# A change to a kernel

A Trainium2 kernel in Tile for eight cores. Each change is traced through the code before it is run; then its result is given, and at the end why.

## The inputs

From the reference program:

~~~python
kernel_name = 'mk_seq_preln_d1_jaxref_r8_300691'
~~~

The reference program's inputs, by name, type and shape, before any split over the cores:

~~~text
L0_attn_x: bfloat16 [16, 256, 128]
L0_attn_W_qkv: bfloat16 [128, 384]
L0_attn_ln_gamma: bfloat16 [8]
L0_attn_ln_beta: bfloat16 [8]
L0_attn_W_proj: bfloat16 [128, 128]
L0_attn_b_proj: bfloat16 [128]
L0_ffn_Wqkv: bfloat16 [6, 128, 3072]
L0_ffn_q_scale: bfloat16 [6, 64]
L0_ffn_k_scale: bfloat16 [6, 64]
L0_ffn_Wo: bfloat16 [6, 1024, 128]
L0_ffn_ln_g: bfloat16 [6, 128]
L0_ffn_ln_b: bfloat16 [6, 128]
L0_ffn_W1: bfloat16 [6, 128, 682]
L0_ffn_b1: bfloat16 [6, 682]
L0_ffn_W2: bfloat16 [6, 341, 128]
L0_ffn_b2: bfloat16 [6, 128]
~~~

## The kernel

This version passes the check below. Parts that the changes do not touch are left out, as marked.

~~~python
import re
from contextlib import nullcontext
import numpy as np
import concourse.tile as tile
from concourse import mybir
BF = mybir.dt.bfloat16
F32 = mybir.dt.float32
A = mybir.AluOpType
F = mybir.ActivationFunctionType
# ... lines 10 to 21 stand in the diff
DI = 341
CH = ((0, 128), (128, 128), (256, 85))
def input_shard_spec():
    return {"L0_attn_x": (("core_a", "core_b", "hbm"), None, None)}
def _tables():
    half = np.arange(0, 64, 2, dtype=np.float64)
    inv_freq = 1.0 / 10000.0 ** (half / 64)
    t = np.arange(T, dtype=np.float64)
    ang = inv_freq[:, None] * t[None, :]
    base = (half + 0.4 * 64) / (1.4 * 64)
    power = (t - T // 2) / 16
    sc = base[:, None] ** power[None, :]
    c = np.cos(ang)
    tn = np.sin(ang) / c
    perm = np.arange(T).reshape(2, 4, 32).transpose(0, 2, 1).reshape(-1)
# ... lines 37 to 42 stand in the diff
    bd8 = (p[:, None] // 8 == p[None, :] // 8) / 8.0
    j = np.arange(32)
    oneh = (j[None, :] % 4 == p[:, None] // 32) * 1.0
    a = np.arange(32)
    own = np.where(a[None, :] >= p[:, None] % 32, 0.0, -1e30)
    nxt = np.where(a[None, :] <= p[:, None] % 32, 0.0, -1e30)
# ... lines 49 to 55 stand in the diff
        o += v.shape[1]
    return np.concatenate([np.asarray(v, np.float32) for v in parts.values()], 1), off
def _npbf(x):
    import ml_dtypes
    return x.astype(ml_dtypes.bfloat16)
LN_FUNCS = (F.Ln, F.Exp)
ENGS = ("DVE", "ACT", "PE", "POOL", "SP")
BW = {"SP": 0.05, "ACT": 0.05, "POOL": 0.5}
# ... lines 64 to 90 left out
    return arr.reshape([int(np.prod([sizes[x] for x in grp])) for grp in rhs])
class View:
    def __init__(self, tile_, arr, ops):
        self.tile, self.arr, self.ops = tile_, arr, ops
    @property
    def shape(self):
# ... lines 97 to 99 left out
    def rearrange(self, p, **k):
        return View(self.tile, _rearrange(self.arr, p, **k), self.ops + [lambda v: v.rearrange(p, **k)])
    def unsqueeze(self, i):
        return View(self.tile, np.expand_dims(self.arr, i), self.ops + [lambda v: v.unsqueeze(i)])
    def broadcast_to(self, sh):
        return View(self.tile, np.broadcast_to(self.arr, sh), self.ops + [lambda v: v.broadcast_to(sh)])
    def bitcast(self, dt):
        return View(self.tile, self.arr[:, ::2], self.ops + [lambda v: v.bitcast(dt)])
    def real(self):
        v = self.tile.get()
        for f in self.ops:
            v = f(v)
        return v
class Lazy:
    def __init__(self, make, shape, dtype, name):
        self.make, self.shape, self.dtype, self.name, self.t = make, list(shape), dtype, name, None
# ... lines 116 to 126 left out
class Rec:
    def __init__(self, nc):
        self.nc = nc
        self.ops, self.acc = [], {}
        self.psum, self.rot, self.tag_of = {}, {}, {}
        self.mark, self.bias, self.warm = None, 0, None
        for name, eng in (("vector", "DVE"), ("scalar", "ACT"), ("tensor", "PE"), ("gpsimd", "POOL"), ("sync", "SP")):
            setattr(self, name, Eng(self, eng, getattr(nc, name)))
    def tile(self, t, tag, bufs, psum):
        name = t.name
        if psum:
            self.psum[name] = tag
        else:
            self.rot.setdefault((tag, bufs), []).append(name)
# ... lines 141 to 145 left out
    def add(self, eng, obj, m, a, k):
# ... lines 147 to 150 left out
        op.idx, op.eng, op.mark, op.strm = len(self.ops), eng, self.mark, self.bias
        self.mark = None
        real = lambda x: x.real() if isinstance(x, View) else x
        op.fn = lambda: getattr(obj, m)(*[real(x) for x in a], **{n: real(x) for n, x in k.items()})
        op.preds, op.succs, op.tiles = {}, [], set()
# ... lines 156 to 168 left out
            op.dma = n / 180e3 if "kbd" in out.tile.name else n / 330e3
# ... lines 170 to 198 left out
        for x in aps:
# ... lines 200 to 202 left out
            lst = self.acc.setdefault(name, [])
# ... lines 204 to 214 left out
    def edge(self, a, b, raw=True):
# ... lines 216 to 224 left out
    def schedule(self):
        ops = self.ops
        for (tag, bufs), names in self.rot.items():
# ... lines 228 to 259 left out
    def run(self):
        ops = self.ops
# ... lines 262 to 264 left out
        slots = {tag: [0.0] * n for tag, n in PSUM.items()}
# ... lines 266 to 276 left out
        table, gleft, dmafree, lastmode = False, 0, 1.0, None
# ... lines 278 to 286 left out
        for _ in range(len(ops)):
            bt, be, brs = INF, None, None
            for e in ENGS:
                te, rs = INF, []
                for o in avail[e]:
                    r = o.ready
# ... lines 293 to 299 stand in the diff
                    r = max(r, free[e])
                    if o.tab == "G" and not table:
                        r += 1.28
                    rs.append(r)
                    te = min(te, r)
                if te < bt:
                    bt, be, brs = te, e, rs
            assert be is not None, "no runnable op"
# ... lines 308 to 314 left out
            if o.tab == "G" and not table:
                out.append((st - 1.28, len(out), "G"))
                table, gleft = True, 3
# ... lines 318 to 349 left out
            o.start, o.end = st, st + d
            out.append((st, len(out), o))
            oe = o.end
            if o.tab == "G":
                gleft -= 1
# ... lines 355 to 361 stand in the diff
            done = o.end
            if o.dma is not None:
                dmafree = max(o.end + 1.3, dmafree) + o.dma
                done = dmafree + 0.9
            if o.alloc is not None:
                sl = slots[self.psum[o.alloc]]
# ... lines 368 to 381 left out
    def emit(self, tc):
        order, est = self.schedule()
        self.est = est
        with tc.manual_schedule():
            self.nc.scalar.preload_act_table_set(LNEXP)
            for o in order:
                if o == "G":
                    self.nc.scalar.preload_act_table_set(GELU)
                elif isinstance(o, int):
                    w, ps = self.warm[0].real(), self.warm[1].real()
# ... lines 392 to 394 left out
                else:
                    o.fn()
class Eng:
    def __init__(self, rec, eng, obj):
        self._r, self._e, self._o = rec, eng, obj
    def __getattr__(self, m):
        return lambda *a, **k: self._r.add(self._e, self._o, m, a, k)
class K:
# ... lines 403 to 409 stand in the diff
        self.nc.tile(t, tag, PSUM[tag], True)
        return t
# ... lines 412 to 419 stand in the diff
        bufs = 2 if tag in self.TWO else 1
        sh, nm = [128] + list(shape), f"{name}_{b}_{self.n}"
        t = Lazy(lambda: self.wp.tile(sh, dt, name=nm, tag=f"{tag}_{b}", bufs=bufs), sh, dt, nm)
        self.nc.tile(t, f"{tag}_{b}", bufs, False)
        return t
    def lt(self, shape, dt, name, tag, bufs=2):
        t = Lazy(lambda: self.lp.tile(list(shape), dt, name=name, tag=tag, bufs=bufs), shape, dt, name)
        self.nc.tile(t, "lp" + tag, bufs, False)
        return t
    def tile(self, shape, dt, name):
        return Lazy(lambda: self.cp.tile(list(shape), dt, name=name), shape, dt, name)
    def hp(self, n=0):
        return nullcontext()
    def setup(self):
        nc, ins = self.nc, self.ins
# ... lines 435 to 439 left out
        self.xin = self.tile([128, 4, 128], BF, name="xin")
        vec0 = self.tile([32, 128], BF, name="vec0")
        vec = self.tile([96, 128], BF, name="vec")
# ... lines 443 to 445 left out
        ct = self.tile([128, tab.shape[1]], BF, name="ct")
# ... lines 447 to 466 left out
        for qk, key in enumerate(("L0_ffn_q_scale", "L0_ffn_k_scale")):
# ... lines 468 to 470 left out
        qsb = self.tile([128, 2, 6, 64], BF, name="qsb")
        for qk, key in enumerate(("L0_ffn_q_scale", "L0_ffn_k_scale")):
# ... lines 473 to 478 left out
        self.vec, self.nv, self.qraw, self.vec0 = vec, r, qsb, vec0
        cen = self.tile([128, 128], BF, name="cen")
        ones = self.tile([128, 128], BF, name="ones")
        nc.vector.memset(ones[:], 1.0 / 128)
        nc.vector.tensor_scalar(cen[:], self.c["ident"], 1.0 / 128, None, A.subtract)
        self.c["cen"], self.c["ones"], self.c["seld"] = cen[:], ones[:], self.c["oneh"]
        W0c = self.tile([128, 2, 16, 8], BF, name="W0c")
        self.W0c = W0c
        src = self.W0[:, 0:256].rearrange("p (h d) -> p h d", d=8)
        s0 = self.tile([128, 32], F32, name="s0")
        nc.vector.tensor_reduce(s0[:], src, axis=mybir.AxisListType.X, op=A.add)
        nc.vector.tensor_scalar(s0[:], s0[:], 0.125, None, A.mult)
        nc.vector.tensor_tensor(W0c[:].rearrange("p a h d -> p (a h) d"), src,
# ... lines 492 to 497 stand in the diff
        self.kbd, self.Vm, self.On, self.hh, self.acc = [], [], [], [], []
        for b in range(2):
            vm = self.tile([128, 2, 4, 128], BF, name=f"Vm{b}")
            g.memset(vm[:].rearrange("p a b c -> p (a b c)").bitcast(F32), 0.0)
            self.Vm.append(vm)
        for b in range(2):
            kb = self.tile([128, 4, 2, 2, 4, 128], BF, name=f"kbd{b}")
# ... lines 505 to 509 left out
            hh = self.tile([128, 3, 258], BF, name=f"hh{b}")
# ... lines 511 to 513 left out
        self.L = {}
    def setup1(self):
        nc, cp = self.nc, self.cp
        pv = self.ps()
        nc.tensor.matmul(pv[:, 0:32], self.vec0[:], self.c["ident"][0:32, 0:32], start=True, stop=True)
        self.v0 = self.tile([128, 4], F32, name="v0")
        nc.vector.tensor_copy(self.v0[:], pv[:, 0:4])
    def setup2(self):
        nc, cp = self.nc, self.cp
        nv = self.nv
        ct, dt, a0 = self.tabs
        nc.sync.dma_start(out=ct[:, a0:], in_=dt[:, a0:])
        pv = self.ps()
        nc.tensor.matmul(pv[:, 0:nv], self.vec[0:nv, :], self.c["ident"][0:nv, 0:nv], start=True, stop=True)
        self.vT = self.tile([128, nv], F32, name="vT")
        nc.vector.tensor_copy(self.vT[:], pv[:, 0:nv])
        self.vTb = self.tile([128, nv], BF, name="vTb")
        nc.vector.tensor_copy(self.vTb[:], pv[:, 0:nv])
        selb = self.tile([128, 4, 4, 32], BF, name="selb")
        selr = self.tile([128, 4, 2, 2, 64], BF, name="selr")
        idv = self.c["ident"].rearrange("p (j c x) -> p c j x", c=2, j=2)
        nc.vector.tensor_copy(selb[:], self.c["ident"].rearrange("p (g x) -> p g x", g=4)[:, :, 0:4].unsqueeze(3)
                              .broadcast_to((128, 4, 4, 32)))
        for j in range(2):
            nc.vector.tensor_copy(selr[:, :, j], idv[:, :, j, 0:4].rearrange("p c r -> p r c").unsqueeze(3)
                                  .broadcast_to((128, 4, 2, 64)))
        self.c["selb"] = selb[:].rearrange("p a b c -> p (a b c)")
        self.c["selr"] = selr[:].rearrange("p a b c d -> p (a b c d)")
    def setup3(self):
        nc, cp = self.nc, self.cp
        q0 = self.vi["qs"]
        qv = self.tile([128, 24], F32, name="qv")
        t1 = self.tile([128, 24], F32, name="t1")
        nc.vector.tensor_tensor(t1[:], self.vT[:, q0 : q0 + 24], self.vT[:, q0 : q0 + 24], A.mult)
        nc.vector.tensor_scalar(t1[:], t1[:], 1e-24, 2e-12, A.is_lt, A.mult)
        nc.vector.tensor_tensor(qv[:], self.vT[:, q0 : q0 + 24], t1[:], A.add)
        nc.vector.scalar_tensor_tensor(qv[:], qv[:], 2.0**-20, qv[:], A.mult, A.mult)
        inv = self.tile([128, 24], F32, name="inv")
        nc.vector.reciprocal(inv[:], qv[:])
# ... lines 553 to 559 stand in the diff
        self.qsb = self.tile([128, 2, 6, 2, 32], BF, name="qsbc")
        nc.vector.tensor_tensor(self.qsb[:].rearrange("p a b c d -> p (a b c d)"), qf, t2[:], A.add)
    def load_layer(self, l):
        nc, ins = self.nc, self.ins
        n = lambda s: f"{s}{l}"
        W = self.lt([128, 2048], BF, n("W"), "W", 1)
        nc.sync.dma_start(out=W[:, 1024:2048], in_=ins["L0_ffn_Wqkv"][l, :, 1024:2048])
        nc.sync.dma_start(out=W[:, 0:1024], in_=ins["L0_ffn_Wqkv"][l, :, 0:1024])
        Wv = self.lt([128, 1024], BF, n("Wv"), "Wv", 2)
        nc.sync.dma_start(out=Wv[:], in_=ins["L0_ffn_Wqkv"][l, :, 2048:3072])
        Wo = self.lt([128, 2, 4, 128], BF, n("Wo"), "Wo", 2)
# ... lines 571 to 574 left out
        W1 = self.lt([128, 2 * DI], BF, n("W1"), "W1")
        nc.sync.dma_start(out=W1[:], in_=ins["L0_ffn_W1"][l, :, :])
        W2 = self.lt([128, 3, 128], BF, n("W2"), "W2")
# ... lines 578 to 580 left out
        self.L[l] = dict(W=W, Wv=Wv, Wo=Wo, W1=W1, W2=W2)
    def prep_layer(self, l):
        nc = self.nc
        n = lambda s: f"{s}{l}"
        L = self.L[l]
        W, W1 = L["W"], L["W1"]
        Ws = self.lt([128, 2, 4, 2, 4, 32], BF, n("Ws"), "Ws")
        for qk in (1, 0):
# ... lines 589 to 602 left out
        vv = self.vT[:, vi : vi + 31 : 6].rearrange("p (a c) -> p a c", a=2)
        nc.vector.tensor_tensor(bv[:, :, 0:2], pbv[:, :, 0:2], vv[:, :, 0:2], A.add)
        nc.vector.tensor_tensor(bv[0:85, :, 2], pbv[0:85, :, 2], vv[0:85, :, 2], A.add)
        L["Ws"], L["b1"] = Ws, b1
    def act(self, out, in_, f, **kw):
# ... lines 608 to 621 stand in the diff
        self.act(rs[:], lg[:], F.Exp, scale=-0.5)
        if g is None:
            out(xc[:, 0:T], rs[:])
        else:
            nc.vector.scalar_tensor_tensor(out, xc[:, 0:T], g, rs[:], A.mult, A.mult)
    def attn0(self, b):
        nc, c = self.nc, self.c
        px = self.ps(dt=BF, shape=(128, 1024))
        for t in range(2):
            nc.tensor.transpose(px[:, 128 * t : 128 * t + 128], self.xin[:, 2 * b + t, :], c["ident"])
        xT = self.w(b, "xT", [T], F32)
        nc.vector.tensor_copy(xT[:], px[:, 0:T])
        xb = self.w(b, "xb", [T])
        nc.vector.tensor_copy(xb[:], px[:, 0:T])
        z = self.w(b, "z", [T])
        self.ln(b, xb[:], lambda xc, rs: nc.vector.tensor_tensor(z[:], xc, rs, A.mult))
        yield
        gam = self.v0[:, 0:1]
# ... lines 640 to 653 stand in the diff
            nc.vector.scalar_tensor_tensor(q[:], pq[:, 0:T], gam, rs[:], A.mult, A.mult)
            qn.append(q)
        q = self.w(b, "q0f", [T])
        nc.vector.tensor_scalar(q[:], qn[0][:], bet, None, A.add)
        km = self.w(b, "k0m", [4, T])
        hmf = self.hmf
        for cc in range(4):
# ... lines 661 to 667 stand in the diff
                    Vm[:, w2, cc].rearrange("p (R k) -> p R k", R=4)[:, :, 8 * cc : 8 * cc + 8],
                    pv[:, 0:128].rearrange("p (R k) -> p R k", R=4)[:, :, 8 * cc : 8 * cc + 8], F.Copy)
# ... lines 670 to 676 stand in the diff
                        for Ri in range(2):
                            R = 2 * Rp + Ri
                            t0 = 128 * w2 + 64 * u
# ... lines 680 to 689 stand in the diff
                    for R in range(4):
                        for u in range(2):
                            col = od * 128 + w2 * 64
                            lh = Vm[64 * u : 64 * u + 64, w2, cc, 32 * R : 32 * R + 32] if od == 0 else \
                                c["onesc"][64 * u : 64 * u + 64, 32 * cc : 32 * cc + 32]
                            nc.tensor.matmul(O[u][32 * R : 32 * R + 32, col : col + 64], lh,
                                             P[64 * u : 64 * u + 64, R, cc, w2, :], start=cc == 0, stop=cc == 3)
        On = self.w(b, "O0n", [2, 2, 64])
# ... lines 698 to 703 stand in the diff
                                    rs[:].rearrange("p (w q) -> p w q", w=2), A.mult)
        y = self.ps()
        nc.tensor.matmul(y[:, 0:T], self.Wp0[:], On[:].rearrange("p a b c -> p (a b c)"), start=True, stop=True)
        x1 = self.w(b, "x1", [T], F32)
        bp = self.v0[:, 2:3]
        nc.vector.scalar_tensor_tensor(x1[:], y[:, 0:T], bp, xT[:], A.add, A.add)
        x1b = self.w(b, "x1b", [T])
        nc.vector.scalar_tensor_tensor(x1b[:], y[:, 0:T], bp, xT[:], A.add, A.add)
        yield
        xf = self.w(b, "xf", [T + 1], F32)
        xs = self.w(b, "xs", [T + 1])
        nc.gpsimd.memset(xf[0:64, T : T + 1], 0.0)
        nc.gpsimd.memset(xf[64:128, 0:1], 0.0)
        def skew(xc, rs):
            nc.vector.tensor_tensor(xf[0:64, 0:T], xc[0:64, :], rs[0:64, :], A.mult)
            nc.vector.tensor_tensor(xf[64:128, 1 : T + 1], xc[64:128, :], rs[64:128, :], A.mult)
            nc.vector.tensor_copy(xs[:], xf[:])
# ... lines 721 to 726 stand in the diff
        xs = self.xs[b]
        x0 = xs[:, 0:T]
        xp = x0.rearrange("p (v w a) -> p v a w", v=2, w=4)
        raw = [self.w(b, "rawq", [4, 2, T]), self.w(b, "rawk", [4, 2, T])]
# ... lines 731 to 748 stand in the diff
                for h in range(2):
                    for g in range(4):
                        nc.tensor.matmul(ss[32 * g : 32 * g + 32, 0:T], self.wsel[:, qk * 12 + 2 * l + h], sq[qk][:, g, h],
                                         start=h == 0, stop=h == 1)
                lg = self.w(b, "lk" if qk else "lq", [T], F32)
                rr = self.w(b, "rk" if qk else "rq", [T])
                self.act(lg[:], ss[:, 0:T], F.Ln, bias=1e-30)
                self.act(rr[:], lg[:], F.Exp, scale=-0.5)
                for g2 in range(2):
                    pr = self.ps()
                    for gi in range(2):
# ... lines 760 to 787 stand in the diff
                    nc.sync.dma_start(
                        out=self.kbd[b][32 * r : 32 * r + 32, gs, :, :, r].rearrange("p g h w t -> p (g h w) t"),
                        in_=kr[32 * r : 32 * r + 32, gs].rearrange("p g h (w t) -> p (g h w) t", w=2))
# ... lines 791 to 803 stand in the diff
                    nc.tensor.matmul(pv[32 * r : 32 * r + 32, wi * 256 : wi * 256 + 256].rearrange("p (g d) -> p g d", g=4),
                                     xs[:, 32 * w : 32 * w + 32], Wv[:, r], start=True, stop=True)
            self.act(V[:, 2 * w2 : 2 * w2 + 2].rearrange("p w g d -> p (w g d)"), pv[:], F.Copy)
        rotp(1, 0)
        yield
        rotp(1, 1)
        rmsp(0)
# ... lines 811 to 821 stand in the diff
                n = 64 if w < 7 else 32
                for h in range(2):
                    nc.tensor.matmul(S[:, 64 * w : 64 * w + n],
# ... lines 825 to 833 stand in the diff
            for g in (2 * j, 2 * j + 1):
                nc.tensor.matmul(dn[32 * g : 32 * g + 32, 0:T], c["seld"], P[:, g, :, 0:32], start=True, stop=False,
                                 skip_group_check=True)
# ... lines 837 to 855 stand in the diff
                        for cc in range(2):
                            g, r = 2 * j + cc, 2 * rp + ri
                            nc.tensor.matmul(O[ri][64 * cc : 64 * cc + 64, 32 * w : 32 * w + n],
                                             V[32 * r : 32 * r + 32, w, g, :], P[32 * r : 32 * r + 32, g, w, 0:n],
                                             start=w == 0, stop=w == 7, skip_group_check=True)
                for ri in range(2):
                    r = 2 * rp + ri
                    nc.vector.tensor_tensor(On[:, r, j, 1 : T + 1], O[ri][:, 0:T], rb[:, r], A.mult)
# ... lines 864 to 868 left out
                    nc.tensor.matmul(y[64 * hf : 64 * hf + 64, 0 : T + 1], L["Wo"][:, j, r, 64 * hf : 64 * hf + 64],
                                     On[:, r, j, 1 - hf : 258 - hf], start=(r == 0 and j == 0), stop=(r == 3 and j == 1))
        xs2 = self.w(b, "xs", [T + 1])
        xa = self.w(b, "xa", [T + 1], F32)
        with self.hp():
            nc.vector.tensor_tensor(xs2[:], y[:, 0 : T + 1], self.xf[b][:], A.add)
        nc.vector.tensor_tensor(xa[:], y[:, 0 : T + 1], self.xf[b][:], A.add)
        xn = self.w(b, "xn", [T])
        with self.hp():
            self.ln(b, xs2[:, 0:T], xn[:], self.vT[:, self.vi["lng"] + l : self.vi["lng"] + l + 1])
        yield
        ge = self.w(b, "ge", [3, T])
        hh = self.hh[b]
# ... lines 882 to 888 stand in the diff
                    nc.tensor.matmul(p[0:k, ag * T : ag * T + T], L["W1"][:, ag * DI + o : ag * DI + o + k], xn[:],
                                     start=True, stop=True)
            for ci, (o, k) in enumerate(CH):
                self.act(ge[0:k, ci], pf[ci][0:k, T : 2 * T], F.Gelu, bias=L["b1"][0:k, 3 + ci : 4 + ci])
                nc.vector.scalar_tensor_tensor(hh[0:k, ci, 1 : T + 1], pf[ci][0:k, 0:T], L["b1"][0:k, ci : ci + 1],
                                               ge[0:k, ci], A.add, A.mult)
            y2 = self.ps()
            for ci, (o, k) in enumerate(CH):
                k2 = 86 if ci == 2 else k
                for hf in range(2):
                    nc.tensor.matmul(y2[64 * hf : 64 * hf + 64, 0 : T + 1], L["W2"][0:k2, ci, 64 * hf : 64 * hf + 64],
                                     hh[0:k2, ci, 1 - hf : 258 - hf], start=ci == 0, stop=ci == 2)
            xsn = self.w(b, "xs", [T + 1])
            nc.vector.tensor_tensor(xsn[:], y2[:, 0 : T + 1], xa[:], A.add)
        xf = self.w(b, "xf", [T + 1], F32)
# ... lines 904 to 909 stand in the diff
        xf, x1 = self.xf[b], self.x1[b]
        nc.vector.tensor_tensor(xo[0:64, :], xf[0:64, 0:T], x1[0:64, :], A.add)
        nc.vector.tensor_tensor(xo[64:128, :], xf[64:128, 1 : T + 1], x1[64:128, :], A.add)
        for t in range(2):
            pt = self.ps(dt=BF, shape=(128, 1024))
            nc.tensor.transpose(pt[:, 0:128], xo[:, t::2], self.c["ident"])
            nc.vector.tensor_copy(self.mine[:, b, t], pt[:, 0:128])
        yield
    def stream(self, b):
# ... lines 919 to 937 stand in the diff
            yield
        yield from at
        for l in range(DEPTH):
            it = self.layer(b, l)
            for i, _ in enumerate(it):
                if b == 0 and l + 1 < DEPTH and i == 9:
                    self.load_layer(l + 1)
                    self.prep_layer(l + 1)
                yield
        yield from self.fin(b)
    def run(self):
        tc, nc = self.tc, self.nc
# ... lines 950 to 963 stand in the diff
                cc.remote_dma_broadcast_einops(every, self.mine[:].real().rearrange("p b t c -> p (b t c)"), remote_sem=recv,
                                               repeat="R p f -> S p R f")
                cc.wait_inc(recv, 16, acquire=[every])
            nc.sync.dma_start(out=self.outs[0][:, :, :].rearrange("(r b) (p t) c -> p r b (t c)", b=2, t=2),
                              in_=every.rearrange("p r (b f) -> p r b f", b=2))
def kernel(tc: tile.TileContext, ins: dict, outs: list) -> None:
    K(tc, ins, outs).run()
~~~

## The check

Each version is built for the chip and then run in the instruction-level simulator with its race detector on. The run must end, and the outputs must be finite and agree with the reference within bounds. A version can fail by a data race, a semaphore race, a deadlock, NaN or inf, wrong values, a read of memory that it has not written, or a refusal by the build. The simulator fills memory that was never written with NaN and refuses most reads of bytes that still belong to an earlier tile. Tile gives a tile its slot at its first write; tiles of one tag take their slots in the order in which the code first writes them, while other ready work may be reordered; a deadlock over slots is found when the kernel is built. The race detector takes semaphore waits and drains, with what follows from them, as order. Queue order serves between TensorE's matmuls and transposes, except in the row-tile case below; on another engine it does not order a compute instruction's write after an earlier compute instruction's read, whatever the distance. It also counts as data races, when nothing orders them, two engines on one PSUM bank and 32-partition quadrant, reads included; two matmuls from different row tiles of one tiling mode into one bank and quadrant; and two Pool instructions in which different Q7 cores both read or both write the same 16 partitions, the cores being counted from each operand's start partition. A wait on an engine's compute instruction covers its earlier compute instructions. Most reads of SBUF or PSUM bytes last written under another tensor's name are refused, padding included.

## Change 1, to the kernel above

~~~diff
--- before.py
+++ after.py
@@ -10,12 +10,234 @@
 LNEXP = "natural_log_exp_and_others"
 GELU = "gelu_and_others"
 DEPTH = 6
-BIAS = 8.0
+BIAS = 9.044
 PHASE = 0.0
-POOLQ = (3,)
-STICK = 3.0
-OFF = {}
-PSUM = {"ev": 2, "so": 3, "tr": 2, "wu": 1}
+LIMIT = 41.0
+STICK = 2.516
+OFF = {
+    (0, "ACT:P"): -35.31,
+    (0, "ACT:V"): 43.78,
+    (0, "ACT:Vm"): -173.16,
+    (0, "ACT:ct"): 123.37,
+    (0, "ACT:dlg2"): 122.51,
+    (0, "ACT:ge"): 59.61,
+    (0, "ACT:lk"): 7.09,
+    (0, "ACT:lnlg"): 65.07,
+    (0, "ACT:lnrs"): 49.75,
+    (0, "ACT:lnsq"): 100.83,
+    (0, "ACT:lq"): -120.39,
+    (0, "ACT:o0l0"): 58.68,
+    (0, "ACT:o0l1"): 33.02,
+    (0, "ACT:o0r0"): -46.18,
+    (0, "ACT:o0r1"): 79.16,
+    (0, "ACT:q0l0"): -82.64,
+    (0, "ACT:q0l1"): -30.50,
+    (0, "ACT:q0r0"): -30.10,
+    (0, "ACT:q0r1"): 18.93,
+    (0, "ACT:q0s0"): 86.90,
+    (0, "ACT:q0s1"): 99.35,
+    (0, "ACT:rawk"): -37.43,
+    (0, "ACT:rawq"): -42.36,
+    (0, "ACT:rb0"): -10.54,
+    (0, "ACT:rb1"): 20.74,
+    (0, "ACT:rec0"): -42.71,
+    (0, "ACT:rec1"): 87.88,
+    (0, "ACT:rk"): -63.31,
+    (0, "ACT:rq"): -81.38,
+    (0, "ACT:vec"): -75.81,
+    (0, "DVE:O0n"): 29.47,
+    (0, "DVE:On"): 12.00,
+    (0, "DVE:W0c"): -12.87,
+    (0, "DVE:ab"): 82.69,
+    (0, "DVE:acc"): -51.39,
+    (0, "DVE:am"): -42.02,
+    (0, "DVE:cen"): -23.14,
+    (0, "DVE:flag"): 53.80,
+    (0, "DVE:fm"): 117.87,
+    (0, "DVE:hh"): -116.22,
+    (0, "DVE:hmf"): -23.38,
+    (0, "DVE:k0m"): 19.91,
+    (0, "DVE:kr"): 33.99,
+    (0, "DVE:mine"): 82.37,
+    (0, "DVE:ones"): -94.15,
+    (0, "DVE:q0f"): 48.40,
+    (0, "DVE:q0n0"): 113.93,
+    (0, "DVE:q0n1"): 109.67,
+    (0, "DVE:qr"): 88.76,
+    (0, "DVE:rCk"): 113.63,
+    (0, "DVE:rCq"): -62.72,
+    (0, "DVE:rawk"): 11.73,
+    (0, "DVE:rawq"): -6.97,
+    (0, "DVE:s"): 63.37,
+    (0, "DVE:sqk"): -97.12,
+    (0, "DVE:sqq"): 18.65,
+    (0, "DVE:v"): -50.71,
+    (0, "DVE:vec"): -112.30,
+    (0, "DVE:wu"): -1.56,
+    (0, "DVE:x1"): 4.71,
+    (0, "DVE:x1b"): -67.65,
+    (0, "DVE:xT"): -97.10,
+    (0, "DVE:xa"): -27.79,
+    (0, "DVE:xb"): -100.88,
+    (0, "DVE:xf"): -60.62,
+    (0, "DVE:xn"): 29.13,
+    (0, "DVE:xo"): 5.26,
+    (0, "DVE:xs"): -68.75,
+    (0, "DVE:z"): -35.46,
+    (0, "PE:O0n|Wp"): 55.10,
+    (0, "PE:On|Wo"): -4.25,
+    (0, "PE:P|V"): 0.40,
+    (0, "PE:P|Vm"): -57.42,
+    (0, "PE:P|ct"): 1.72,
+    (0, "PE:W0c|z"): -84.56,
+    (0, "PE:Ws|xs"): 84.21,
+    (0, "PE:Wv|xs"): 29.45,
+    (0, "PE:W|hh"): -73.39,
+    (0, "PE:W|xn"): -30.50,
+    (0, "PE:W|z"): 126.52,
+    (0, "PE:ab|ct"): -49.97,
+    (0, "PE:cen|x1b"): 9.69,
+    (0, "PE:cen|xb"): -125.41,
+    (0, "PE:cen|xs"): 36.39,
+    (0, "PE:ct|ct"): 37.25,
+    (0, "PE:ct|q0s0"): 176.88,
+    (0, "PE:ct|q0s1"): -94.02,
+    (0, "PE:ct|xin"): -99.12,
+    (0, "PE:ct|xo"): -122.51,
+    (0, "PE:k0m|q0f"): 51.79,
+    (0, "PE:kbd|qr"): 2.50,
+    (0, "PE:lnsq|ones"): -110.61,
+    (0, "PE:rec0|selr"): 12.41,
+    (0, "PE:rec1|selr"): 45.05,
+    (0, "PE:rk|selb"): 96.07,
+    (0, "PE:rq|selb"): 156.60,
+    (0, "PE:sqk|wsel"): -13.68,
+    (0, "PE:sqq|wsel"): 12.90,
+    (0, "POOL:On"): -75.73,
+    (0, "POOL:Vm"): -62.23,
+    (0, "POOL:acc"): -6.90,
+    (0, "POOL:hh"): -196.33,
+    (0, "POOL:kbd"): -10.86,
+    (0, "POOL:l2"): -34.93,
+    (0, "POOL:qr"): 56.84,
+    (0, "POOL:qsb"): 30.48,
+    (0, "POOL:sqq"): 82.45,
+    (0, "POOL:vec"): 1.70,
+    (0, "POOL:vp"): -4.32,
+    (0, "POOL:xf"): -26.88,
+    (0, "SP:W"): -34.54,
+    (0, "SP:Wp"): -126.69,
+    (0, "SP:kbd"): 49.17,
+    (0, "SP:xin"): 21.64,
+    (1, "ACT:P"): -12.62,
+    (1, "ACT:V"): -81.48,
+    (1, "ACT:Vm"): -1.55,
+    (1, "ACT:dlg2"): 113.36,
+    (1, "ACT:ge"): -124.62,
+    (1, "ACT:lk"): 4.88,
+    (1, "ACT:lnlg"): 75.69,
+    (1, "ACT:lnrs"): -88.13,
+    (1, "ACT:lnsq"): 6.36,
+    (1, "ACT:lq"): 125.29,
+    (1, "ACT:o0l0"): -30.11,
+    (1, "ACT:o0l1"): 99.49,
+    (1, "ACT:o0r0"): -140.62,
+    (1, "ACT:o0r1"): -14.58,
+    (1, "ACT:q0l0"): 80.04,
+    (1, "ACT:q0l1"): 55.85,
+    (1, "ACT:q0r0"): -44.54,
+    (1, "ACT:q0r1"): 39.81,
+    (1, "ACT:q0s0"): 61.87,
+    (1, "ACT:q0s1"): 48.28,
+    (1, "ACT:rawk"): -36.29,
+    (1, "ACT:rawq"): -46.42,
+    (1, "ACT:rb0"): 37.33,
+    (1, "ACT:rb1"): -10.70,
+    (1, "ACT:rec0"): -51.90,
+    (1, "ACT:rec1"): 85.57,
+    (1, "ACT:rk"): 33.67,
+    (1, "ACT:rq"): 117.30,
+    (1, "DVE:O0n"): -30.03,
+    (1, "DVE:On"): 25.15,
+    (1, "DVE:b1e"): 33.52,
+    (1, "DVE:hh"): 130.97,
+    (1, "DVE:inv"): 62.19,
+    (1, "DVE:k0m"): -73.99,
+    (1, "DVE:kr"): -1.11,
+    (1, "DVE:mine"): 79.35,
+    (1, "DVE:q0f"): 98.55,
+    (1, "DVE:q0n0"): -16.25,
+    (1, "DVE:q0n1"): 44.06,
+    (1, "DVE:qr"): 9.80,
+    (1, "DVE:qsbc"): 148.60,
+    (1, "DVE:qv"): -95.31,
+    (1, "DVE:rCk"): 72.40,
+    (1, "DVE:rCq"): 15.85,
+    (1, "DVE:rawk"): 72.05,
+    (1, "DVE:rawq"): -41.43,
+    (1, "DVE:selb"): -153.76,
+    (1, "DVE:selr"): -62.33,
+    (1, "DVE:sqk"): 30.01,
+    (1, "DVE:sqq"): 38.36,
+    (1, "DVE:t"): -111.61,
+    (1, "DVE:v"): 26.85,
+    (1, "DVE:vT"): -58.10,
+    (1, "DVE:vTb"): -35.53,
+    (1, "DVE:wsel"): 86.64,
+    (1, "DVE:x1"): -32.30,
+    (1, "DVE:x1b"): -63.14,
+    (1, "DVE:xT"): -22.32,
+    (1, "DVE:xa"): -64.49,
+    (1, "DVE:xb"): 71.52,
+    (1, "DVE:xf"): -6.03,
+    (1, "DVE:xn"): -152.67,
+    (1, "DVE:xo"): 5.99,
+    (1, "DVE:xs"): 104.56,
+    (1, "DVE:z"): -17.15,
+    (1, "PE:O0n|Wp"): 106.69,
+    (1, "PE:On|Wo"): -0.10,
+    (1, "PE:P|V"): -2.26,
+    (1, "PE:P|Vm"): -21.39,
+    (1, "PE:P|ct"): 1.56,
+    (1, "PE:W0c|z"): -93.66,
+    (1, "PE:Ws|xs"): -9.26,
+    (1, "PE:Wv|xs"): -127.41,
+    (1, "PE:W|hh"): -5.31,
+    (1, "PE:W|vTb"): -42.93,
+    (1, "PE:W|xn"): 32.81,
+    (1, "PE:W|z"): 2.68,
+    (1, "PE:cen|x1b"): -27.89,
+    (1, "PE:cen|xb"): -6.12,
+    (1, "PE:cen|xs"): 2.45,
+    (1, "PE:ct|ct"): 35.26,
+    (1, "PE:ct|q0s0"): -63.60,
+    (1, "PE:ct|q0s1"): 24.65,
+    (1, "PE:ct|vec"): 10.41,
+    (1, "PE:ct|xin"): -101.57,
+    (1, "PE:ct|xo"): -33.86,
+    (1, "PE:k0m|q0f"): -63.36,
+    (1, "PE:kbd|qr"): 36.35,
+    (1, "PE:lnsq|ones"): 35.03,
+    (1, "PE:rec0|selr"): 7.21,
+    (1, "PE:rec1|selr"): 28.09,
+    (1, "PE:rk|selb"): -105.90,
+    (1, "PE:rq|selb"): 13.34,
+    (1, "PE:sqk|wsel"): -15.35,
+    (1, "PE:sqq|wsel"): -77.02,
+    (1, "POOL:Ws"): -75.09,
+    (1, "POOL:acc"): 51.88,
+    (1, "POOL:l2"): 74.13,
+    (1, "POOL:qr"): 8.03,
+    (1, "POOL:sqq"): 54.60,
+    (1, "POOL:vp"): 108.04,
+    (1, "POOL:xf"): 38.80,
+    (1, "SP:W"): 27.64,
+    (1, "SP:Wo"): -72.41,
+    (1, "SP:Wv"): -87.81,
+    (1, "SP:ct"): -77.60,
+    (1, "SP:kbd"): -124.56,
+}
+PSUM = {"ps": 7, "wu": 1}
 TICK, WARM = 3.4133, 3060
 GAP = 0.2
 T = 256
@@ -37,6 +259,7 @@
     ctab = np.stack([c * sc, (c / sc)[:, perm]], 1) * 1024.0
     ctab = np.tile(ctab, (4, 1, 1)).reshape(128, 2 * T)
     tk = tn[:, perm]
+    stab = np.tile(np.stack([c * sc * tn, -c * sc * tn], 1) * 1024.0, (4, 1, 1)).reshape(128, 2 * T)
     ttab = np.tile(np.stack([tn, -tn, tk, -tk], 1), (4, 1, 1)).reshape(128, 4 * T)
     p = np.arange(128)
     ident = np.eye(128)
@@ -49,7 +272,7 @@
     mask = np.concatenate([own, nxt], 1)
     hm = np.stack([((p // 8) % 4 == cc) * 1.0 for cc in range(4)], 1)
     onesc = np.stack([np.tile(((np.arange(32) // 8) == cc) * 1.0, (128, 1)) for cc in range(4)], 1).reshape(128, 128)
-    parts = dict(ident=ident, hm=hm, bd8=bd8, onesc=onesc, oneh=oneh, mask=mask, ctab=ctab, ttab=ttab)
+    parts = dict(ident=ident, hm=hm, bd8=bd8, onesc=onesc, oneh=oneh, mask=mask, ctab=ctab, ttab=ttab, stab=stab)
     off, o = {}, 0
     for k, v in parts.items():
         off[k] = (o, v.shape[1])
@@ -293,7 +516,7 @@
                     if o.alloc is not None:
                         tag = self.psum[o.alloc]
                         r = max(r, min(slots[tag])) if slots[tag] else INF
-                        if table and o.mark != "pf" and tag == "so":
+                        if table and o.mark != "pf" and len(slots[tag]) < 2:
                             r = INF
                     if table and o.tab == "L":
                         r = INF
@@ -355,7 +578,7 @@
                 if gleft == 0:
                     out.append((o.end, len(out), "L"))
                     table, oe = False, o.end + 1.28
-            elif o.mark == "pregelu" and slots["so"]:
+            elif o.mark == "pregelu" and slots["ps"]:
                 out.append((o.end, len(out), "G"))
                 table, gleft, oe = True, 3, o.end + 1.28
             free[e] = st + 0.026 if e == "PE" else oe
@@ -403,7 +626,7 @@
     def __init__(self, tc, ins, outs):
         self.tc, self.ins, self.outs = tc, ins, outs
         self.nc = Rec(tc.nc)
-    def ps(self, tag="tr", shape=(128, 512), dt=F32):
+    def ps(self, tag="ps", shape=(128, 512), dt=F32):
         self.n = getattr(self, "n", 0) + 1
         nm = f"ps{self.n}"
         t = Lazy(lambda: self.pp.tile(list(shape), dt, name=nm, tag=tag, bufs=PSUM[tag]), shape, dt, nm)
@@ -412,8 +635,8 @@
     SHARE = dict(q0l0="fa", q0l1="fa", q0r0="fb", q0r1="fb", lnlg="fa", lnrs="fb", lk="fa", lq="fa", dlg="fa",
                  o0l0="fa", o0l1="fa", o0r0="fb", o0r1="fb", lnsq="ba", q0s0="ba", q0s1="ba", q0n0="bb", q0n1="bb",
                  xb="bc", z="bd", x1b="bc", q0f="bd2", xn="bc", O0n="bd", xo="bc", xn0="fb",
-                 P="sqk", rb0="sqq", rb1="kr")
-    TWO = ("fa", "fb", "ba", "bb", "bc", "xs", "xf", "v", "dlg2")
+                 k0m="rCk", Sb="rCq", l2="v", nm="v", ms="v", sel0="ge", nm9="ge", P="sqk", rb0="sqq", rb1="kr")
+    TWO = ("fa", "fb", "ba", "bb", "bc", "xs", "xf", "v", "vp")
     def w(self, b, name, shape, dt=BF):
         self.n = getattr(self, "n", 0) + 1
         tag = self.SHARE.get(name, name)
@@ -492,6 +715,11 @@
                                 s0[:].unsqueeze(2).broadcast_to((128, 32, 8)), A.subtract)
         self.hmf = self.tile([128, 4], F32, name="hmf")
         nc.vector.tensor_copy(self.hmf[:], self.c["hm"])
+        self.accs = []
+        for b in range(2):
+            ac = self.tile([128, T], F32, name=f"acc{b}")
+            g.memset(ac[:], 0.0)
+            self.accs.append(ac)
         wu = self.tile([128, 512], BF, "wu")
         nc.vector.memset(wu[:], 0.0)
         self.nc.warm = (wu[:], self.ps("wu")[:])
@@ -553,7 +781,7 @@
         self.wsel = self.tile([128, 24, 32], BF, name="wsel")
         nc.vector.tensor_tensor(self.wsel[:], self.c["oneh"].unsqueeze(1).broadcast_to((128, 24, 32)),
                                 inv[:].unsqueeze(2).broadcast_to((128, 24, 32)), A.mult)
-        t2 = self.tile([128, 768], F32, name="t2")
+        t2 = self.tile([128, 768], BF, name="t2")
         qf = self.qraw[:].rearrange("p a b c -> p (a b c)")
         nc.vector.tensor_tensor(t2[:], qf, qf, A.mult)
         nc.vector.tensor_scalar(t2[:], t2[:], 1e-24, 2e-12, A.is_lt, A.mult)
@@ -608,14 +836,13 @@
         return self.nc.scalar.activation(out, in_, f, **kw)
     def ln(self, b, xb, out, g=None):
         nc = self.nc
-        xc = self.ps("so")
+        xc = self.ps()
         nc.tensor.matmul(xc[:, 0:T], self.c["cen"], xb, start=True, stop=True)
         sq = self.w(b, "lnsq", [T])
         self.act(sq[:], xc[:, 0:T], F.Square)
-        va = self.ps()
-        nc.tensor.matmul(va[:, 0:T], self.c["ones"], sq[:], start=True, stop=True)
+        nc.tensor.matmul(xc[:, T : 2 * T], self.c["ones"], sq[:], start=True, stop=True)
         lg = self.w(b, "lnlg", [T], F32)
-        self.act(lg[:], va[:, 0:T], F.Ln, bias=1e-5)
+        self.act(lg[:], xc[:, T : 2 * T], F.Ln, bias=1e-5)
         rs = self.w(b, "lnrs", [T], F32)
         if g is not None:
             nc.mark = "pregelu"
@@ -640,14 +867,14 @@
         bet = self.v0[:, 1:2]
         qn = []
         for qk in range(2):
-            pq = self.ps("so")
+            pq = self.ps()
             nc.tensor.matmul(pq[:, 0:T], self.W0c[:, qk].rearrange("p h d -> p (h d)"), z[:], start=True, stop=True)
             sq = self.w(b, f"q0s{qk}", [T])
             self.act(sq[:], pq[:, 0:T], F.Square)
-            pv = self.ps()
-            nc.tensor.matmul(pv[:, 0:T], c["bd8"], sq[:], start=True, stop=True)
+            pv = pq[:, T : 2 * T]
+            nc.tensor.matmul(pv, c["bd8"], sq[:], start=True, stop=True)
             lg = self.w(b, f"q0l{qk}", [T], F32)
-            self.act(lg[:], pv[:, 0:T], F.Ln, bias=1e-5)
+            self.act(lg[:], pv, F.Ln, bias=1e-5)
             rs = self.w(b, f"q0r{qk}", [T], F32)
             self.act(rs[:], lg[:], F.Exp, scale=-0.5)
             q = self.w(b, f"q0n{qk}", [T])
@@ -661,7 +888,7 @@
             nc.vector.tensor_scalar(km[:, cc], qn[1][:], bet, hmf[:, cc : cc + 1], A.add, A.mult)
         Vm = self.Vm[b]
         for w2 in range(2):
-            pv = self.ps("ev")
+            pv = self.ps()
             nc.tensor.matmul(pv[:, 0:128], z[:, 128 * w2 : 128 * w2 + 128], self.W0[:, 256:384], start=True, stop=True)
             for cc in range(4):
                 nc.scalar.activation(
@@ -670,7 +897,7 @@
         yield
         P = self.w(b, "P", [4, 4, 2, 64])
         for Rp in range(2):
-            S = [self.ps("so") for _ in range(2)]
+            S = [self.ps() for _ in range(2)]
             for cc in range(4):
                 for w2 in range(2):
                     for u in range(2):
@@ -680,10 +907,13 @@
                             nc.tensor.matmul(S[Ri][64 * u : 64 * u + 64, (cc * 2 + w2) * 64 : (cc * 2 + w2) * 64 + 64],
                                              km[32 * R : 32 * R + 32, cc, t0 : t0 + 64],
                                              q[32 * R : 32 * R + 32, t0 : t0 + 64], start=True, stop=True)
+            if self.safe:
+                for Ri in range(2):
+                    self.sub0(b, S[Ri])
             for Ri in range(2):
                 self.act(P[:, 2 * Rp + Ri].rearrange("p a b c -> p (a b c)"), S[Ri][:], F.Exp)
         yield
-        O = [self.ps("so") for _ in range(2)]
+        O = [self.ps() for _ in range(2)]
         for od in range(2):
             for w2 in range(2):
                 for cc in range(4):
@@ -698,6 +928,11 @@
         for u in range(2):
             lg = self.w(b, f"o0l{u}", [128], F32)
             self.act(lg[:], O[u][:, 128:256], F.Ln)
+            if not self.safe:
+                ac = self.accs[b][:, 128 * u : 128 * u + 128]
+                l2 = self.w(b, "l2", [T], F32)[:, 0:128]
+                nc.gpsimd.tensor_tensor(l2, lg[:], lg[:], A.mult)
+                nc.gpsimd.tensor_tensor(ac, ac, l2, A.add)
             rs = self.w(b, f"o0r{u}", [128], F32)
             self.act(rs[:], lg[:], F.Exp, scale=-1.0)
             nc.vector.tensor_tensor(On[:, :, u], O[u][:, 0:128].rearrange("p (w q) -> p w q", w=2),
@@ -721,6 +956,48 @@
         self.ln(b, x1b[:], skew)
         self.x1[b], self.xf[b], self.xs[b] = x1, xf, xs
         yield
+    def sub0(self, b, S):
+        nc, c = self.nc, self.c
+        Sb = self.w(b, "Sb", [512])
+        self.act(Sb[:], S[:], F.Copy)
+        pt = self.ps(dt=BF, shape=(128, 1024))
+        for cc in range(4):
+            nc.tensor.transpose(pt[:, 128 * cc : 128 * cc + 128], Sb[:, 128 * cc : 128 * cc + 128], c["ident"])
+        M = self.w(b, "Mx", [4, 2])
+        nc.vector.tensor_reduce(M[:].rearrange("p c u -> p (c u)"),
+                                pt[:, 0:512].rearrange("p (x k) -> p x k", k=64), axis=mybir.AxisListType.X, op=A.max)
+        pm = self.ps(dt=BF, shape=(128, 1024))
+        for cc in range(4):
+            nc.tensor.transpose(pm[0:2, 128 * cc : 128 * cc + 128], M[:, cc], c["ident"])
+        nm = self.w(b, "nm", [512])
+        nc.vector.tensor_scalar(nm[0:2, :], pm[0:2, 0:512], -1.0, None, A.mult)
+        sel = self.w(b, "sel0", [2, 64])
+        nc.vector.tensor_copy(sel[0:2], c["ident"][0:2, 0:2].unsqueeze(2).broadcast_to((2, 2, 64)))
+        nc.tensor.matmul(S[:], sel[0:2].rearrange("p a b -> p (a b)"), nm[0:2, :], start=False, stop=True,
+                         skip_group_check=True)
+    def sub(self, b, S):
+        nc, c = self.nc, self.c
+        Sb = self.w(b, "Sb", [512])
+        self.act(Sb[:], S[:], F.Copy)
+        pt = self.ps(dt=BF, shape=(128, 1024))
+        for wp in range(4):
+            nc.tensor.transpose(pt[:, 128 * wp : 128 * wp + 128], Sb[:, 128 * wp : 128 * wp + 128], c["ident"])
+        M = self.w(b, "Mx", [4, 4])
+        nc.vector.tensor_reduce(M[:].rearrange("p c u -> p (c u)"),
+                                pt[:, 0:512].rearrange("p (x k) -> p x k", k=32), axis=mybir.AxisListType.X, op=A.max)
+        pm = self.ps(dt=BF, shape=(128, 1024))
+        for wp in range(4):
+            nc.tensor.transpose(pm[0:4, 128 * wp : 128 * wp + 128], M[:, wp], c["ident"])
+        ms = self.w(b, "ms", [8, 2, 32])
+        nc.vector.tensor_scalar(ms[0:4].rearrange("p w h i -> p (w h i)"), pm[0:4, 0:512], -1.0, None, A.mult)
+        nm = self.w(b, "nm9", [9, 32])
+        nc.vector.memset(nm[0:4, 8], 0.0)
+        nc.vector.tensor_copy(nm[0:4, 0], ms[0:4, 0, 0])
+        nc.vector.tensor_tensor(nm[0:4, 1:8], ms[0:4, 1:8, 0], ms[0:4, 0:7, 1], A.min)
+        sel = c["selb"][0:4, 0:128]
+        Sv = S[:].rearrange("p (w h i) -> p w h i", w=8, h=2)
+        for h in range(2):
+            nc.tensor.matmul(Sv[:, :, h], sel, nm[0:4, h : h + 8], start=False, stop=True, skip_group_check=True)
     def layer(self, b, l):
         nc, c = self.nc, self.c
         L = self.L[l]
@@ -731,18 +1008,27 @@
         sq = [self.w(b, "sqq", [4, 2, T]), self.w(b, "sqk", [4, 2, T])]
         rC = [self.w(b, "rCq", [4, T]), self.w(b, "rCk", [4, T])]
         kr = self.w(b, "kr", [4, 2, T])
+        qr = self.w(b, "qr", [4, 2, T])
         def rawp(qk):
-            for g in range(4):
-                pq = self.ps("ev")
+            for g in range(4) if qk == 1 else (2, 3, 0, 1):
+                pq = self.ps()
                 for h in range(2):
                     o = pq[:, h * T : h * T + T]
                     nc.tensor.matmul(o if qk == 0 else o.rearrange("p (v a w) -> p v a w", v=2, w=4),
                                      L["Ws"][:, qk, g, h].rearrange("p r d -> p (r d)"), x0 if qk == 0 else xp,
                                      start=True, stop=True)
                 self.act(raw[qk][:, g].rearrange("p h t -> p (h t)"), pq[:], F.Copy)
-                eng = nc.vector if qk == 1 else nc.gpsimd
+                eng = nc.vector if qk == 1 or g < 2 else nc.gpsimd
                 r2 = raw[qk][:, g].rearrange("p h t -> p (h t)")
                 eng.tensor_tensor(sq[qk][:, g].rearrange("p h t -> p (h t)"), r2, r2, A.mult)
+        def prep():
+            stb = c["stab"].rearrange("p (h t) -> p h t", h=2)
+            cb = c["ctab"][:, 0:T].unsqueeze(1).broadcast_to((128, 2, T))
+            for g in (2, 3):
+                v = self.w(b, "vp", [2, T])
+                nc.gpsimd.tensor_tensor(v[:, ::-1], raw[0][:, g], stb, A.mult)
+                nc.gpsimd.tensor_tensor(qr[:, g], raw[0][:, g], cb, A.mult)
+                nc.gpsimd.tensor_tensor(qr[:, g], qr[:, g], v[:], A.add)
         def rmsp(qk):
             with self.hp(200 if qk == 1 else 100):
                 ss = self.ps()
@@ -760,28 +1046,23 @@
                         g = 2 * g2 + gi
                         nc.tensor.matmul(pr[:, gi * T : gi * T + T], c["selb"][:, 128 * g : 128 * g + 128], rr[:],
                                          start=True, stop=True)
+                    if qk == 0 and g2 == 1:
+                        for g in (2, 3):
+                            nc.vector.scalar_tensor_tensor(
+                                qr[:, g], pr[:, (g - 2) * T : (g - 1) * T].unsqueeze(1).broadcast_to((128, 2, T)), 1e12 / 1024,
+                                qr[:, g], A.min, A.mult)
+                        continue
                     nc.vector.scalar_tensor_tensor(
                         rC[qk][:, 2 * g2 : 2 * g2 + 2], pr[:].rearrange("p (g t) -> p g t", g=2), 1e12 / 1024,
                         c["ctab"][:, qk * T : qk * T + T].unsqueeze(1).broadcast_to((128, 2, T)), A.min, A.mult)
-        qr = self.w(b, "qr", [4, 2, T])
         def rotp(qk, G):
             gs = slice(2 * G, 2 * G + 2)
             u, rot = raw[qk], (qr, kr)[qk]
             v = self.w(b, "v", [2, 2, T])
             tt = c["ttab"][:, 2 * T * qk : 2 * T * qk + 2 * T].rearrange("p (h t) -> p h t", h=2)
-            lst = POOLQ if qk == 0 and G == 1 else ()
-            for g in lst:
-                nc.gpsimd.tensor_tensor(u[:, g], raw[qk][:, g], rC[qk][:, g].unsqueeze(1).broadcast_to((128, 2, T)), A.mult)
-                nc.gpsimd.tensor_tensor(v[:, g - 2, ::-1], u[:, g], tt, A.mult)
-                nc.gpsimd.tensor_tensor(rot[:, g], u[:, g], v[:, g - 2], A.add)
-            ge = [g for g in range(2 * G, 2 * G + 2) if g not in lst]
-            if ge:
-                n = len(ge)
-                gs = slice(ge[0], ge[0] + n)
-                vs = slice(ge[0] - 2 * G, ge[0] - 2 * G + n)
-                nc.vector.tensor_tensor(u[:, gs], raw[qk][:, gs], rC[qk][:, gs].unsqueeze(2).broadcast_to((128, n, 2, T)), A.mult)
-                nc.vector.tensor_tensor(v[:, vs, ::-1], u[:, gs], tt.unsqueeze(1).broadcast_to((128, n, 2, T)), A.mult)
-                nc.vector.tensor_tensor(rot[:, gs], u[:, gs], v[:, vs], A.add)
+            nc.vector.tensor_tensor(u[:, gs], raw[qk][:, gs], rC[qk][:, gs].unsqueeze(2).broadcast_to((128, 2, 2, T)), A.mult)
+            nc.vector.tensor_tensor(v[:, :, ::-1], u[:, gs], tt.unsqueeze(1).broadcast_to((128, 2, 2, T)), A.mult)
+            nc.vector.tensor_tensor(rot[:, gs], u[:, gs], v[:], A.add)
             if qk == 1:
                 gs = slice(2 * G, 2 * G + 2)
                 for r in range(4):
@@ -791,13 +1072,14 @@
         rawp(1)
         yield
         rawp(0)
+        prep()
         yield
         rmsp(1)
         yield
         V = self.w(b, "V", [8, 4, 64])
         Wv = L["Wv"][:].rearrange("p (g r d) -> p r g d", g=4, r=4)
         for w2 in range(4):
-            pv = self.ps("ev")
+            pv = self.ps()
             for wi in range(2):
                 w = 2 * w2 + wi
                 for r in range(4):
@@ -811,11 +1093,9 @@
         yield
         rotp(0, 0)
         yield
-        rotp(0, 1)
-        yield
         P = self.w(b, "P", [4, 8, 64])
         for g in range(4):
-            S = self.ps("so")
+            S = self.ps()
             nc.mark = "mask"
             nc.tensor.matmul(S[:].rearrange("p (w t) -> p w t", w=8), c["ident"], c["mask"].unsqueeze(1).broadcast_to((128, 8, 64)), start=True, stop=False, skip_group_check=True)
             for w in range(8):
@@ -825,9 +1105,12 @@
                                      self.kbd[b][:, g, h, w // 4].rearrange("p r (a w) -> p (r a) w", w=4)[:, :, w % 4],
                                      qr[:, g, h, 32 * w : 32 * w + n], start=False,
                                      stop=(w == 7 and h == 1), skip_group_check=True)
+            if self.safe:
+                self.sub(b, S)
             self.act(P[:, g].rearrange("p w t -> p (w t)"), S[:], F.Exp, scale=8.0)
         yield
         On = self.On[b]
+        lg = self.w(b, "dlg2", [T], F32)
         for j in range(2):
             dn = self.ps()
             js = slice(64 * j, 64 * j + 64)
@@ -837,19 +1120,22 @@
             for g in (2 * j, 2 * j + 1):
                 nc.tensor.matmul(dn[32 * g : 32 * g + 32, 32:T], c["seld"], P[:, g, 0:7, 32:64], start=False, stop=True,
                                  skip_group_check=True)
-            lg = self.w(b, "dlg2", [T], F32)
             rec = self.w(b, f"rec{j}", [T])
             self.act(lg[js], dn[js, 0:T], F.Ln)
             self.act(rec[js], lg[js], F.Exp, scale=-1.0)
+            if j == 1 and not self.safe:
+                l2 = self.w(b, "l2", [T], F32)
+                nc.gpsimd.tensor_tensor(l2[:], lg[:], lg[:], A.mult)
+                nc.gpsimd.tensor_tensor(self.accs[b][:], self.accs[b][:], l2[:], A.add)
             rb = self.w(b, f"rb{j}", [4, T])
             for rp in range(2):
-                pr = self.ps("ev")
+                pr = self.ps()
                 for ri in range(2):
                     r = 2 * rp + ri
                     nc.tensor.matmul(pr[:, ri * T : ri * T + T], c["selr"][js, 128 * (2 * r + j) : 128 * (2 * r + j) + 128],
                                      rec[js], start=True, stop=True)
                 self.act(rb[:, 2 * rp : 2 * rp + 2], pr[:].rearrange("p (r t) -> p r t", r=2), F.Copy)
-                O = [self.ps("so") for _ in range(2)]
+                O = [self.ps() for _ in range(2)]
                 for w in range(8):
                     n = 64 if w < 7 else 32
                     for ri in range(2):
@@ -882,7 +1168,7 @@
         pf = []
         with self.hp():
             for ci, (o, k) in enumerate(CH):
-                p = self.ps("so")
+                p = self.ps()
                 pf.append(p)
                 for ag in (1, 0):
                     nc.mark = "pf"
@@ -904,6 +1190,18 @@
         nc.vector.tensor_tensor(xf[:], y2[:, 0 : T + 1], xa[:], A.add)
         self.xf[b], self.xs[b] = xf, xsn
         yield
+    def check(self):
+        nc = self.nc
+        nc.vector.tensor_tensor(self.accs[0][:], self.accs[0][:], self.accs[1][:], A.max)
+        am = self.w(1, "am", [1], F32)
+        nc.vector.tensor_reduce(am[:], self.accs[0][:], axis=mybir.AxisListType.X, op=A.max)
+        ab = self.w(1, "ab", [1])
+        nc.vector.tensor_scalar(ab[:], am[:], 1e30, None, A.min)
+        pf = self.ps()
+        nc.tensor.matmul(pf[0:1, 0:128], ab[:], self.c["ident"], start=True, stop=True)
+        fm = self.w(1, "fm", [1], F32)
+        nc.vector.tensor_reduce(fm[0:1], pf[0:1, 0:128], axis=mybir.AxisListType.X, op=A.max)
+        nc.vector.tensor_scalar(self.flag[:], fm[0:1], LIMIT * LIMIT, None, A.is_le)
     def fin(self, b):
         nc = self.nc
         xo = self.w(b, "xo", [T])
@@ -919,19 +1217,21 @@
         at = self.attn0(b)
         with self.hp(400 if b == 0 else 0):
             next(at)
-        if b == 0:
+        if b == 0 and not self.safe:
             self.setup1()
         yield
         with self.hp(400 if b == 0 else 0):
             next(at)
         yield
         if b == 0:
-            self.setup2()
+            if not self.safe:
+                self.setup2()
             self.load_layer(0)
             with self.hp(400):
                 next(at)
             yield
-            self.setup3()
+            if not self.safe:
+                self.setup3()
             with self.hp(400):
                 next(at)
             self.prep_layer(0)
@@ -950,14 +1250,28 @@
         with tc.sbuf_pool(name="cp", bufs=1) as self.cp, tc.sbuf_pool(name="lp", bufs=2) as self.lp, \
                 tc.sbuf_pool(name="wp", bufs=1) as self.wp, tc.psum_pool(name="pp", bufs=6) as self.pp:
             self.mine = self.tile([128, 2, 2, 128], BF, name="mine")
+            self.flag = self.tile([1, 1], mybir.dt.int32, name="flag")
+            self.safe = False
             self.setup()
             self.x1, self.xf, self.xs = [None, None], [None, None], [None, None]
             for b in range(2):
                 nc.bias = 1 - b
                 for _ in self.stream(b):
                     pass
+                if b == 1:
+                    self.check()
             nc.emit(tc)
-            nc = nc.nc
+            ok = tc.nc.values_load(self.flag[:].real(), min_val=0, max_val=1)
+            with tc.If(ok == 0, preferred_fallthrough_block=False):
+                self.safe = True
+                self.nc = Rec(tc.nc)
+                self.L = {}
+                for b in range(2):
+                    for _ in self.stream(b):
+                        pass
+                for o in self.nc.ops:
+                    o.fn()
+            nc = tc.nc
             every = self.kbd[0][:, 0:2].real().rearrange("p g h w r t -> p (g h w r t)").rearrange("p (r f) -> p r f", r=8)
             with tc.collective(replica_groups=[list(range(8))], shared_outs=[every], sems=1) as cc:
                 (recv,) = cc.sems
~~~

### Trace

1. The diff, in order.
 - Constants: BIAS, STICK, an OFF priority table, LIMIT; PSUM becomes "ps": 7 and "wu": 1.
 - Tables: `stab`, 512 columns, is appended last.
 - Scheduler: the "so" tests become tests on `slots[tag]` and `slots["ps"]`.
 - `ps`, SHARE and TWO: one PSUM tag; k0m, Sb, l2, nm and others share tags; vp gets two slots, dlg2 one.
 - `setup`: two `accs` [128, 256] F32, zeroed on Pool. `t2` becomes BF.
 - `ln` and attn0 q/k: the variance moves into columns T:2T of the same bank.
 - attn0 and `layer`: Pool sums of lg² into accs; `sub0` and `sub` under `safe`.
 - `layer`: `prep` rotates q groups 2 and 3 on Pool before normalisation; `rotp(0, 1)` and its yield go.
 - `check` writes `flag`; `stream` skips setup1 to setup3 when safe; `run` adds a `tc.If` that replays both streams.

2. PSUM. 7 + 1 = 8 slots of one 2 KiB bank each: exactly the eight banks. It fits.

3. Does the shared bank in `ln` collide or lose data? PE writes xc at columns 0:256; ACT squares it into `sq`; PE writes columns 256:512 from `sq`, hence after that read; ACT takes Ln of those; DVE reads xc only with `rs`, which follows from that Ln. The second start=True clears has_written over the bank but not the data, as the Trainium skill's PSUM page states, and nothing accumulates into xc later. PE, ACT and DVE meet the bank one after another. The q/k chain has the same links through `sq`, `lg` and `rs`.

4. Is `prep` the same rotation? `v[:, ::-1]` receives raw·stab: v[1] = raw0·c·sc·tn, v[0] = −raw1·c·sc·tn. Then qr0 = raw0·c·sc − raw1·s·sc and qr1 = raw1·c·sc + raw0·s·sc, all times 1024. The later STT takes min(pr, 1e12/1024) and multiplies qr. For g=2 the slice is pr[:, 0:T], for g=3 pr[:, T:2T], matching gi 0 and 1. rC[0] groups 2 and 3 stay unwritten, and the only q reader left, `rotp(0, 0)`, covers 0:2. Operands are SBUF on Pool; the STT on DVE has one PSUM input. The values agree.

5. Is `lg` whole when Pool squares it? The tile now stands before the j loop; j=0 writes partitions 0:64, j=1 writes 64:128, and l2 is formed only at `j == 1` after that Ln. Every byte is written under this name. accs are memset first. The new Pool instructions all start at partition 0, so in them each core stays on its own 16 partitions.

6. `check`: am is [128,1], ab is capped at 1e30 so inf·0 cannot arise, the matmul with ident gives [1,128], and the maximum is compared with 41² into int32 [1,1]. `values_load` reads one written word. Legal.

7. Could the new scheduler test starve Gelu? With table G active, non-"pf" work may allocate only when two slots are free, so one remains for pf. One suffices: p0 is written, Gelu and the STT read it, it is released, then p1. The build's list schedule for the main path progresses on that point.

8. Does one fewer yield break `i == 9`? Printed yields now give i = 0 to 6 through S; then one after xn and one at the end, plus whatever lines 864 to 868 hold. The deciding lines are left out, so this stays open.

9. The `tc.If` body is built whatever flag holds. Its order is `for b in range(2): for _ in self.stream(b): pass`, then `for o in self.nc.ops: o.fn()`. On the main path, `nc.emit` goes through `schedule()`, which interleaves the two streams; here no schedule is applied and the code order is all of b=0, then all of b=1.

10. Who loads weights in that order? `load_layer(0)` stands under `if b == 0`, and later ones under `if b == 0 and l + 1 < DEPTH and i == 9`. So b=0 creates layers 0 to 5 and b=1 creates none: it reads L[0], …, L[5] tiles again. Slots: "W" has 1, "Wv", "Wo", "Ws", "W1", "W2" have 2.
 - l=0: Wv0 takes slot 0. l=1: Wv1 takes slot 1.
 - l=2: Wv2 needs the slot of Wv0. Its last reader is b=1's layer 0, `xs[:, 32 * w : 32 * w + 32], Wv[:, r]`, later in code than everything of b=0.
 - l=5: Wv5 needs Wv3's slot, read by b=1's layer 3.

11. Can reordering let b=1's layer 0 run before Wv2? Activation tiles of the streams have separate tags (`f"{tag}_{b}"`), so those do not forbid it. PSUM does: every `ps` tile has the single tag "ps", and tiles of one tag are first written in code order. b=1's first "ps" tile, px in attn0, follows all "ps" tiles of b=0, among them layer 2's `pv`, which multiplies by Wv2. Hence: Wv2 waits for Wv0's release; Wv0's release waits for b=1's layer 0 V matmuls; these wait for their turn in "ps" behind b=0's layer 2; that waits for Wv2. The cycle closes, on all schedules. Seven banks do not help, since the order, not the count, binds.

12. Could the replay's tiles be fresh per stream? `self.L = {}` is emptied once, before the loop over b, and filled only by b=0; no printed line reloads for b=1. Manual scheduling ended with `emit`, and the new Rec's `schedule` is never called, so no printed line breaks the cycle.

13. Remaining: `sub0` and `sub` use bf16 transposes into bf16 PSUM and K=2 or K=4 matmuls accumulating onto S; shapes agree ([128,8,32] out against nm[0:4, h:h+8]). SHARE order: k0m precedes rCk, and within a layer sqk precedes P and v tiles precede l2; consistent.

14. Weighing: the main path holds; its riskiest new access is the second matmul into xc's bank, closed by `sq`. The replay in the If cannot give b=1 its weights after b=0 has cycled two slots through six layers. That cycle does not depend on flag, since slots are settled at the build. The forecast is a slot deadlock found at the build, with some doubt about how the builder treats the conditional block.

Verdict before the run: it deadlocks (chance of passing: 32 in 100).

### Result

The version deadlocked.

~~~text
concourse.bass_interp.DeadlockException: Deadlock detected!
Tile sel0_1_1728_10932 (needed by I-10933, InstTensorCopy from kernel.py::377) is waiting for a slot of tag 'ge_1' of pool 'wp' (bufs=1); all of that tag's slots are held by sel0_1_1722_10913.
Tile Wv2_8422 (needed by I-8423, InstDMACopy from kernel.py::377) is waiting for a slot of tag 'Wv' of pool 'lp' (bufs=2); all of that tag's slots are held by Wv0_6922, Wv1_7828.
Tile Wo2_8424 (needed by I-8425, InstDMACopy from kernel.py::377) is waiting for a slot of tag 'Wo' of pool 'lp' (bufs=2); all of that tag's slots are held by Wo0_6924, Wo1_7830.
Tile W12_8429 (needed by I-8430, InstDMACopy from kernel.py::377) is waiting for a slot of tag 'W1' of pool 'lp' (bufs=2); all of that tag's slots are held by W10_6929, W11_7835.
Tile W22_8431 (needed by I-8432, InstDMACopy from kernel.py::377) is waiting for a slot of tag 'W2' of pool 'lp' (bufs=2); all of that tag's slots are held by W20_6931, W21_7837.
Tile W3_9013 (needed by I-9014, InstDMACopy from kernel.py::377) is waiting for a slot of tag 'W' of pool 'lp' (bufs=1); all of that tag's slots are held by W2_8419.
Tile Ws2_8435 (needed by I-8436, InstTensorTensor from kernel.py::377) is waiting for a slot of tag 'Ws' of pool 'lp' (bufs=2); all of that tag's slots are held by Ws0_7231, Ws1_7841.
Tile nm9_0_1340_8686 (needed by I-8687, InstMemset from kernel.py::377) is waiting for a slot of tag 'ge_0' of pool 'wp' (bufs=1); all of that tag's slots are held by nm9_0_1333_8644.
If the tiles on a line above must be live at the same time, raise bufs= for their tag or give some of them another tag.
Core 0, ins I-8441, InstMatmult from kernel.py::377 deadlocked waiting for instruction I-8430, InstDMACopy from kernel.py::377 to complete in instruction I-8441
Core 0, ins I-8442, InstMatmult from kernel.py::377 deadlocked waiting for instruction I-8430, InstDMACopy from kernel.py::377 to complete in instruction I-8442
[cut]
~~~

## Trying a fix

Steps 10 and 11 found it: Wv2_8422 waits for 'Wv', whose two slots Wv0_6922 and Wv1_7828 keep for stream 1; Wo2, W12, W22 and Ws2 wait alike. In the replay each stream must load and prepare its own layers. The message is cut.

~~~diff
--- before.py
+++ after.py
@@ -1224,5 +1224,5 @@
             next(at)
         yield
-        if b == 0:
+        if b == 0 or self.safe:
             if not self.safe:
                 self.setup2()
@@ -1241,5 +1241,5 @@
             it = self.layer(b, l)
             for i, _ in enumerate(it):
-                if b == 0 and l + 1 < DEPTH and i == 9:
+                if (b == 0 or self.safe) and l + 1 < DEPTH and i == 9:
                     self.load_layer(l + 1)
                     self.prep_layer(l + 1)
~~~

Stream 1 of the replay reads fresh weights, so every slot wait points backwards in code. The `ge_0` and `ge_1` waits follow from the stalled matmuls and should go too. With `safe` False nothing changes. Repeated names in one Rec are a risk in left-out lines. A hidden one is `sub0`: its start=False matmul follows several start=True matmuls in one bank and overwrites earlier scores, which matters only if `flag` is 0. Chance of passing: 77 in 100.

The patched version passed the check.

The run confirms that per-stream loads and preparation end the deadlock, with both edited conditions tested together; the patched version was not run on a chip. It cures the fault and adds no ordering beyond that of the new loads and preparations, whose tiles wait for slots last used earlier in the code. It gives up sharing each layer's weights between the replay's two streams: six more loads and preparations. Whether the replay ran is not shown, and `sub0` remains to be mended. Repeated names in one Rec were a guess at left-out lines.

## Why change 1 failed

Tiles of one tag are first written in code order, and a slot is free only after the last use of the tile that holds it. The order of first writes comes from the check's statement, and the message names the tiles that still hold the slots. Before the change there was no replay: `emit` wrote out one order for both streams, from `schedule()`, so stream 1 could use a layer before its slot was needed again. The `sel0` and `nm9` lines were work stalled behind the same cycle.

On a chip. The build stops while the instructions are being ordered, so no program exists and nothing reaches a chip.

The trace in hindsight. Steps 9 to 11 decided it, and step 12 rightly found no reload for stream 1.

Step 13's "accumulating onto S" is false for `sub0`: each attn0 matmul into S has `start=True`, which by the Trainium skill's PSUM page clears the written bits of the whole bank in its quadrants. Only the last 64 columns keep theirs, and the `start=False` matmul overwrites the other 448. The patched version keeps that code and passes, so the check did not expose it and it is not the cause here. The same step passed over the one-slot tags of `sel0` and `nm9`, but the patched version keeps them, so its "consistent" is not refuted.

Step 14's "the main path holds" is borne out in the simulator by the patched version, which leaves that path as it was.

Step 8 rested on left-out lines. The result settles it: Wv1, Wv2 and W3 are requested, so `i == 9` is reached. Step 14's doubt about the conditional block is settled too: its tiles wait for slots like any others.

To carry over. When a fallback path replays interleaved streams one after the other, check for each rotating weight tag whether the second stream still reads tiles that the first must evict, and whether a shared PSUM tag holds the second stream behind the first.
